# Halving the convolution's input loads: even row windows come from DRAM, odd windows are copied on chip, with buffers re-split and statistics regrouped

A Trainium2 kernel in raw Bass, reviewed for correctness before it was run.

## The reference

~~~python
import numpy as np
import jax
import jax.numpy as jnp
def _softmax(x, axis=-1):
    return jax.nn.softmax(x, axis=axis)
def _gelu(x):
    return jax.nn.gelu(x, approximate=True)
def _silu(x):
    return jax.nn.silu(x)
def _sigmoid(x):
    return jax.nn.sigmoid(x)
def _layernorm(x, axis=-1, eps=1e-5):
    m = jnp.mean(x, axis=axis, keepdims=True)
    v = jnp.var(x, axis=axis, keepdims=True)
    return (x - m) / jnp.sqrt(v + eps)
def _scatter_add(tgt, idx, src, axis=0):
    return tgt.at[idx].add(src)
def _segment_sum(src, seg, n):
    return jax.ops.segment_sum(src, seg, n)
kernel_name = 'mk_conv_seq_d1_conv_nchw32_0fd8ea'
def setup_inputs(seed: int = 0):
    np.random.seed(seed)
    _w = jnp.asarray
    def _rec_inputs():
        import jax
        import jax.numpy as jnp
        _gk = jax.random.key(seed)
        x = -7.109e-05 + 0.9999 * jax.random.normal(jax.random.fold_in(_gk, 1), (8, 32, 512, 512), jnp.float32)
        return x
    x = _rec_inputs()
    def _L0_conv_setup():
        import jax, jax.numpy as jnp
        import numpy as np
        from jax import lax
        B, CIN, COUT, H, W, K, KS = (8, 32, 32, 512, 512, 4, 3)
        EPS = 1e-05
        key = jax.random.key(seed)
        ks = jax.random.split(key, 4)
        x = jax.random.normal(ks[0], (B, CIN, H, W), jnp.float32)
        kernels = jax.random.normal(ks[1], (K, COUT, CIN, KS, KS), jnp.float32) * 0.05
        w_att = jax.random.normal(ks[2], (K, CIN), jnp.float32) * 0.1
        b_att = jax.random.normal(ks[3], (K,), jnp.float32) * 0.01
        gamma = jnp.ones((COUT,), jnp.float32)
        beta = jnp.zeros((COUT,), jnp.float32)
        return {'x': x, 'kernels': kernels, 'w_att': w_att, 'b_att': b_att, 'gamma': gamma, 'beta': beta}
    _L0_conv_all = _L0_conv_setup()
    _L0_conv_in = {k: v for k, v in _L0_conv_all.items() if k in ('kernels', 'w_att', 'b_att', 'gamma', 'beta', )}
    del _L0_conv_all
    return {
        "x": x,
        "L0_conv_kernels": _L0_conv_in["kernels"],
        "L0_conv_w_att": _L0_conv_in["w_att"],
        "L0_conv_b_att": _L0_conv_in["b_att"],
        "L0_conv_gamma": _L0_conv_in["gamma"],
        "L0_conv_beta": _L0_conv_in["beta"],
    }
def reference(x, L0_conv_kernels, L0_conv_w_att, L0_conv_b_att, L0_conv_gamma, L0_conv_beta):
    import jax
    import jax.numpy as jnp
    def _L0_conv_ref(x, kernels, w_att, b_att, gamma, beta):
        import jax, jax.numpy as jnp
        import numpy as np
        from jax import lax
        B, CIN, COUT, H, W, K, KS = (8, 32, 32, 512, 512, 4, 3)
        EPS = 1e-05
        pooled = x.mean(axis=(2, 3))
        att = jax.nn.softmax(pooled @ w_att.T + b_att, axis=1)
        k_comb = jnp.einsum('bk,koiuv->boiuv', att, kernels)
        def conv_one(xi, wi):
            return lax.conv_general_dilated(xi[None], wi, window_strides=(1, 1), padding='SAME', dimension_numbers=('NCHW', 'OIHW', 'NCHW'))[0]
        out = jax.vmap(conv_one)(x, k_comb)
        mean = out.mean(axis=(0, 2, 3))
        var = out.var(axis=(0, 2, 3))
        scale = (gamma * lax.rsqrt(var + EPS))[None, :, None, None]
        out = (out - mean[None, :, None, None]) * scale + beta[None, :, None, None]
        return jnp.maximum(out, 0.0)
    def _gn(v, G=16, eps=1e-5):
        B_, C_, H_, W_ = v.shape
        g = v.reshape(B_, G, C_ // G, H_, W_)
        m = jnp.mean(g, axis=(2, 3, 4), keepdims=True)
        s = jnp.var(g, axis=(2, 3, 4), keepdims=True)
        return ((g - m) / jnp.sqrt(s + eps)).reshape(v.shape)
    def _ln_c(v, eps=1e-6):
        m = jnp.mean(v, axis=1, keepdims=True)
        s = jnp.var(v, axis=1, keepdims=True)
        return (v - m) / jnp.sqrt(s + eps)
    def _ln_t(v, eps=1e-5):
        m = jnp.mean(v, axis=-1, keepdims=True)
        s = jnp.var(v, axis=-1, keepdims=True)
        return (v - m) / jnp.sqrt(s + eps)
    def _to_tokens(v):
        B_, C_, H_, W_ = v.shape
        return v.reshape(B_, C_, H_ * W_).transpose(0, 2, 1)
    def _from_tokens(t, like):
        B_, C_, H_, W_ = like.shape
        return t.transpose(0, 2, 1).reshape(B_, C_, H_, W_)
    x = _L0_conv_ref(x, L0_conv_kernels, L0_conv_w_att, L0_conv_b_att, L0_conv_gamma, L0_conv_beta)
    return x
_drawn_inputs = setup_inputs
def setup_inputs(seed=0):
    import zlib
    import numpy as np
    out = dict(_drawn_inputs(seed))
    spreads = {'L0_conv_gamma': (1.0, 0.2), 'L0_conv_beta': (0.0, 0.1)}
    factors = {'L0_conv_w_att': 56.985, 'L0_conv_b_att': 4.224}
    for name, (base, spread) in spreads.items():
        noise = np.random.default_rng([zlib.crc32(name.encode()), seed]).standard_normal(out[name].shape)
        drawn = base * np.exp(spread * noise) if base else spread * noise
        out[name] = jnp.asarray(drawn.astype(out[name].dtype))
    for name, factor in factors.items():
        out[name] = (out[name] * factor).astype(out[name].dtype)
    return out
~~~

## The kernel before

This version passed the check below.

~~~python
from contextlib import ExitStack
import concourse.bass as bass
from concourse import mybir
ALU = mybir.AluOpType
ACT = mybir.ActivationFunctionType
AX_X = mybir.AxisListType.X
F32 = mybir.dt.float32
F32R = mybir.dt.float32r
P = 128
EPS = 1e-5
def dynamic_conv_batchnorm_relu(
    nc: bass.Bass,
    x: bass.AP,
    kernels: bass.AP,
    w_att: bass.AP,
    b_att: bass.AP,
    gamma: bass.AP,
    beta: bass.AP,
    out: bass.AP,
):
    B, CI, H, W = x.shape
    K, CO, _, KS, _ = kernels.shape
    assert (CI, CO, KS) == (32, 32, 3) and K * CO == P
    TAPS = KS + 1
    X = W // 2
    WIN = 8
    TILES = H // (2 * WIN)
    PAIRS = 2
    G = P // CI
    ROW = 2 * (X + 3)
    ODD = X + 3
    FLAT = H * W // P
    BANK = 512
    CHUNKS = TILES * 4
    PIXELS = B * H * W
    RING2 = 4
    assert TILES % 2 == 0 and CI == TILES
    with ExitStack() as ctx:
        def sb(name, shape, dt=F32):
            return ctx.enter_context(nc.sbuf_tensor(name, shape, dt))
        def sem(name):
            return ctx.enter_context(nc.semaphore(name))
        raw = nc.dram_tensor("raw_conv", [B * TILES, CO, G, WIN, X], F32, kind="Internal").ap()
        arena = sb("arena", [P, 8, FLAT])
        x_tile = arena[:, 0:4, :].rearrange("p a n -> p (a n)").rearrange("p (s w c) -> p s w c", s=2, w=WIN)
        raw_tile = arena[:, 4:6, :].rearrange("p s (w c) -> p s w c", w=WIN)
        pool_tile = arena[:, 6:8, :]
        read_tile = arena[:, 0:4, :].rearrange("p s (r f j c) -> p s r f j c", r=2, f=2, j=2)
        norm_tile = arena[:, 4:8, :].rearrange("p s (j r c f) -> p s f r j c", j=2, r=2, f=2)
        head = sb("head", [P, 2, WIN, ROW], F32R)
        rest = sb("rest", [P, 2, WIN, ROW], F32R)
        w_head = sb("w_head", [P, TAPS, P], F32R)
        w_rest = sb("w_rest", [P, TAPS, P], F32R)
        w_sum = sb("w_sum", [P, TAPS * P])
        w_each = sb("w_each", [P, K, TAPS, CO, 2, 2])
        k_rows = sb("k_rows", [P, 2, KS, CI, G])
        k_raw = sb("k_raw", [P, CI, KS, KS])
        ident = sb("ident", [P, P])
        ones = sb("ones", [P, P])
        same_channel = sb("same_channel", [P, CO, G])
        zeros = sb("zeros", [CI, W])
        sums = sb("sums", [P, CI])
        pooled = sb("pooled", [P, CI])
        watt = sb("watt", [P, K, CI])
        batt = sb("batt", [P, K])
        prod = sb("prod", [P, K, CI])
        logit = sb("logit", [P, K])
        small = sb("small", [P, 4])
        expo = sb("expo", [P, K])
        att = sb("att", [P, K])
        stats = sb("stats", [P, CHUNKS, 6])
        triples = sb("triples", [P, B, 3])
        count = sb("count", [P, 1])
        sample_mv = sb("sample_mv", [P, 2])
        total = sb("total", [P, 2])
        fin = sb("fin", [P, 12])
        gam = sb("gam", [P, 1])
        bet = sb("bet", [P, 1])
        scale = sb("scale", [P, 1])
        shift = sb("shift", [P, 1])
        ps = ctx.enter_context(nc.psum_tensor("ps", [P, 8, BANK], F32))
        params_loaded = sem("params_loaded")
        kernels_loaded = sem("kernels_loaded")
        x_loaded = [sem(f"x_loaded{i}") for i in range(2)]
        pool_loaded = [sem(f"pool_loaded{i}") for i in range(2)]
        raw_written = [sem(f"raw_written{i}") for i in range(2)]
        read_loaded = [sem(f"read_loaded{i}") for i in range(RING2)]
        out_written = [sem(f"out_written{i}") for i in range(RING2)]
        pool_summed = sem("pool_summed")
        zeros_set = sem("zeros_set")
        consts_set = sem("consts_set")
        sel_cleared = sem("sel_cleared")
        k_rows_set = sem("k_rows_set")
        taps_turned = sem("taps_turned")
        w_each_done = sem("w_each_done")
        pool_total = sem("pool_total")
        pool_total_read = sem("pool_total_read")
        logits_ready = sem("logits_ready")
        exp_ready = sem("exp_ready")
        weights_ready = sem("weights_ready")
        att_chain = sem("att_chain")
        head_ready = sem("head_ready")
        rest_ready = sem("rest_ready")
        pair_done = sem("pair_done")
        raw_copied = sem("raw_copied")
        stats_done = sem("stats_done")
        aggr_done = sem("aggr_done")
        fin_chain = sem("fin_chain")
        mean_ready = sem("mean_ready")
        var_ready = sem("var_ready")
        dev_ready = sem("dev_ready")
        meansum_ready = sem("meansum_ready")
        varsum_ready = sem("varsum_ready")
        sqrt_ready = sem("sqrt_ready")
        scale_ready = sem("scale_ready")
        normalised = sem("normalised")
        ATT_STEPS = 6 + K
        def tiles_of_sample(eng, b, step):
            step(b, 0, 0)
            step(b, 1, 1)
            with eng.Fori(1, TILES // 2 - 1) as j:
                step(b, 2 * j, 0)
                step(b, 2 * j + 1, 1)
            step(b, TILES - 2, 0)
            step(b, TILES - 1, 1)
        def all_samples(eng, sample):
            sample(0)
            with eng.Fori(1, B - 1) as b:
                sample(b)
            sample(B - 1)
        def fixed(v):
            return isinstance(v, int)
        block = ctx.enter_context(nc.Block())
        @block.sync
        def _(sp):
            sp.dma_start(k_raw[:, :, :, :], kernels.rearrange("k o i u v -> (k o) i u v")).then_inc(kernels_loaded, 16)
            def load_pool(b, c, slot):
                src = x[bass.ds(b, 1), bass.ds(c, 1), :, :].rearrange("b c (p h) w -> (b c p) (h w)", p=P)
                sp.dma_start(pool_tile[:, slot, :], src).then_inc(pool_loaded[slot], 16)
            load_pool(0, 0, 0)
            load_pool(0, 1, 1)
            sp.dma_start(watt[:, :, :], w_att.partition_broadcast(P)).then_inc(params_loaded, 16)
            sp.dma_start(batt[:, :], b_att.partition_broadcast(P)).then_inc(params_loaded, 16)
            for g in range(G):
                for t, v in ((gam, gamma), (bet, beta)):
                    sp.dma_start(t[g:P:G, :], v.rearrange("(c o) -> c o", o=1)).then_inc(params_loaded, 16)
            def load_x(b, t, slot):
                top, bottom = fixed(t) and t == 0, fixed(t) and t == TILES - 1
                for g in range(G):
                    part = x_tile[g:P:G, slot, :, :]
                    cuts = [(0, WIN)]
                    if bottom and g == G - 1:
                        cuts = [(0, WIN - 1), (WIN - 1, WIN)]
                    if not bottom and g == 0:
                        cuts = [(0, 1), (1, WIN)]
                    for w0, w1 in cuts:
                        if (top and g == 0 and w0 == 0) or (bottom and w0 == WIN - 1):
                            src = zeros[:, :].unsqueeze(1)
                        else:
                            row = 2 * WIN * t + 2 * w0 - 1 + g
                            odd = row % 2 if fixed(row) else (g + 1) % 2
                            src = x[bass.ds(b, 1), :, bass.ds(row - odd, 2 * (w1 - w0)), :]
                            src = src.rearrange("b c (w o) x -> (b c) w o x", o=2)[:, :, odd, :]
                        sp.dma_start(part[:, w0:w1, :], src).then_inc(x_loaded[slot], 16)
            with sp.Fori(0, CI // 2 - 1) as c2:
                for slot in range(2):
                    sp.wait_ge(pool_summed, 2 * c2 + slot + 1)
                    load_pool(0, 2 * c2 + 2 + slot, slot)
            def step(b, t, slot):
                n = TILES * b + t
                if fixed(n) and n == 0:
                    sp.wait_ge(zeros_set, 1)
                if not fixed(n) or n >= 2:
                    sp.wait_ge(rest_ready, n - 1)
                load_x(b, t, slot)
                if fixed(b) and b == B - 1:
                    return
                if fixed(t) and t == TILES - 1:
                    return
                first = fixed(t) and t == 0
                for c, s in ([(0, 0), (1, 1)] if first else [(t + 1, (slot + 1) % 2)]):
                    sp.wait_ge(pool_summed, CI * (b + 1) + c - 1)
                    load_pool(b + 1, c, s)
            all_samples(sp, lambda b: tiles_of_sample(sp, b, step))
            def read(n, slot):
                for jb in range(G):
                    src = raw[bass.ds(n, 1), :, :, 2 * jb:2 * jb + 2, :].rearrange("n o q j x -> (n o) q (j x)")
                    dst = read_tile[jb:P:G, slot, :, :, :, :].rearrange("p r f j x -> p (r f) (j x)")
                    sp.dma_start(dst, src).then_inc(read_loaded[slot], 16)
            def write(b, t, slot):
                dst = out[bass.ds(b, 1), :, bass.ds(2 * WIN * t, 2 * WIN), :]
                dst = dst.rearrange("b c (q r) x -> (b c) q (r x)", q=G)
                sp.dma_start(dst, arena[:, 4 + slot, :]).then_inc(out_written[slot], 16)
            for s in range(2):
                sp.wait_ge(raw_written[s], 16 * B * TILES // 2)
            sp.wait_ge(raw_copied, PAIRS * B * TILES)
            for s in range(RING2):
                read(s, s)
            def ring(b, u, more):
                for s in range(RING2):
                    n = TILES * b + RING2 * u + s
                    sp.wait_ge(normalised, 2 * n + 2)
                    if more:
                        read(n + RING2, s)
                    write(b, RING2 * u + s, s)
            with sp.Fori(0, B - 1) as b:
                with sp.Fori(0, TILES // RING2) as u:
                    ring(b, u, True)
            with sp.Fori(0, TILES // RING2 - 1) as u:
                ring(B - 1, u, True)
            ring(B - 1, TILES // RING2 - 1, False)
            for s in range(RING2):
                sp.wait_ge(out_written[s], 16 * B * TILES // RING2)
        @block.gpsimd
        def _(pool):
            nc.gpsimd.memset(zeros[:, :], 0.0).then_inc(zeros_set, 1)
            nc.gpsimd.memset(ident[:, :], 0.0).then_inc(sel_cleared, 1)
            nc.gpsimd.memset(same_channel[:, :, :], 0.0).then_inc(sel_cleared, 1)
            nc.gpsimd.memset(ones[:, :], 1.0).then_inc(consts_set, 1)
            pool.wait_ge(sel_cleared, 2)
            nc.gpsimd.affine_select(out=ident[:, :], in_=ident[:, :], compare_op=ALU.not_equal, fill=1.0,
                                    base=0, pattern=[[-1, P]], channel_multiplier=1).then_inc(consts_set, 1)
            for off in range(G):
                pool.wait_ge(sel_cleared, 2 + off)
                nc.gpsimd.affine_select(out=same_channel[:, :, :], in_=same_channel[:, :, :],
                                        compare_op=ALU.not_equal, fill=1.0 / G, base=-off,
                                        pattern=[[-G, CO], [0, G]],
                                        channel_multiplier=1).then_inc(sel_cleared, 1)
        def split_view(t, slot):
            return t[:, slot, :, :].rearrange("p w (f c) -> p w f c", f=2)[:, :, :, 0:X]
        def x_view(slot):
            return x_tile[:, slot, :, :].rearrange("p w (c f) -> p w f c", f=2)
        @block.scalar
        def _(act):
            def sum_channel(b, c, slot):
                act.wait_ge(pool_loaded[slot], 8 * (CI * b + c - slot) + 16)
                nc.scalar.activation(pool_tile[:, slot, :], pool_tile[:, slot, :], ACT.Copy,
                                     accum_out=sums[:, bass.ds(c, 1)]).then_inc(pool_summed, 1)
            def exponentials(b):
                act.wait_ge(logits_ready, b + 1)
                nc.scalar.activation(expo[:, :], logit[:, :], ACT.Exp, bias=small[:, 0:1],
                                     accum_out=small[:, 1:2]).then_inc(exp_ready, 1)
            def split_head(b, t, slot):
                act.wait_ge(x_loaded[slot], 40 * (TILES * b + t - slot) + 80)
                nc.scalar.activation(split_view(head, slot), x_view(slot), ACT.Copy).then_inc(head_ready, 1)
            def copy_pair(n, half, slot):
                act.wait_ge(pair_done, PAIRS * n + half + 1)
                bank = 4 * slot + 2 * half
                nc.scalar.activation(raw_tile[:, slot, 4 * half:4 * half + 4, :].rearrange("p w c -> p (w c)"),
                                     ps[:, bank:bank + 2, :].rearrange("p a n -> p (a n)"),
                                     ACT.Copy).then_inc(raw_copied, 1)
            def write_raw(n, slot):
                act.wait_ge(raw_copied, PAIRS * n + PAIRS)
                dst = raw[bass.ds(n, 1), :, :, :, :].rearrange("n o q w x -> (n o q) w x")
                act.dma_start(dst, raw_tile[:, slot, :, :]).then_inc(raw_written[slot], 16)
            with act.Fori(0, CI // 2) as c2:
                for slot in range(2):
                    sum_channel(0, 2 * c2 + slot, slot)
            exponentials(0)
            split_head(0, 0, 0)
            def step(b, t, slot):
                n = TILES * b + t
                other = 1 - slot
                if not fixed(n) or n >= 1:
                    copy_pair(n - 1, 1, other)
                    write_raw(n - 1, other)
                last = fixed(n) and n == B * TILES - 1
                if not last:
                    if fixed(t) and t == TILES - 1:
                        split_head(b + 1, 0, other)
                    else:
                        split_head(b, t + 1, other)
                if not (fixed(b) and b == B - 1):
                    if fixed(t) and t == 0:
                        act.wait_ge(pool_total, b + 1)
                        sum_channel(b + 1, 0, 0)
                        sum_channel(b + 1, 1, 1)
                    elif fixed(t) and t == TILES - 1:
                        exponentials(b + 1)
                    else:
                        sum_channel(b + 1, t + 1, other)
                if not fixed(n) or n >= 2:
                    act.wait_ge(raw_written[slot], 8 * (n - slot))
                    act.wait_ge(stats_done, PAIRS * n - 2)
                copy_pair(n, 0, slot)
            all_samples(act, lambda b: tiles_of_sample(act, b, step))
            copy_pair(B * TILES - 1, 1, 1)
            write_raw(B * TILES - 1, 1)
            act.wait_ge(varsum_ready, 1)
            nc.scalar.activation(fin[:, 3:4], fin[:, 2:3], ACT.Sqrt).then_inc(sqrt_ready, 1)
            act.wait_ge(scale_ready, 1)
            def normalise(u):
                for s in range(RING2):
                    act.wait_ge(read_loaded[s], 64 * u + 64)
                    if not fixed(u):
                        act.wait_ge(out_written[s], 16 * u)
                    for f in range(2):
                        nc.scalar.activation(norm_tile[:, s, f, :, :, :], read_tile[:, s, :, f, :, :], ACT.Relu,
                                             bias=shift[:, 0:1], scale=scale[:, 0:1]).then_inc(normalised, 1)
            normalise(0)
            with act.Fori(1, B * TILES // RING2) as u:
                normalise(u)
        @block.vector
        def _(dve):
            for t in (head, rest):
                nc.vector.memset(t[:, :, :, X:ODD].bitcast(F32), 0.0).then_inc(k_rows_set, 1)
            nc.vector.memset(w_each[:, :, :, :, :, :], 0.0).then_inc(k_rows_set, 1)
            nc.vector.memset(k_rows[:, :, :, :, :], 0.0).then_inc(k_rows_set, 1)
            nc.vector.memset(triples[:, :, :], float(H * W // G)).then_inc(k_rows_set, 1)
            dve.wait_ge(kernels_loaded, 16)
            dve.wait_ge(k_rows_set, 4)
            for ro in range(2):
                nc.vector.tensor_copy(k_rows[:, ro, :, :, ro:ro + KS],
                                      k_raw[:, :, :, :].rearrange("p i u v -> p v i u")).then_inc(k_rows_set, 1)
            dve.wait_ge(taps_turned, 1)
            for ro in range(2):
                for dx in range(KS):
                    i = ro * KS + dx
                    turned = ps[:, i // 4, (i % 4) * P:(i % 4 + 1) * P].rearrange("p (k o) -> p k o", k=K)
                    for f in range(2):
                        last = nc.vector.tensor_copy(w_each[:, :, dx + f, :, ro, f], turned)
            last.then_inc(w_each_done, 1)
            def attention(b):
                k0 = ATT_STEPS * b
                dve.wait_ge(pool_total, b + 1)
                nc.vector.tensor_scalar(pooled[:, :], ps[:, 7, 0:CI], 1.0 / (H * W), None,
                                        ALU.mult).then_inc(pool_total_read, 1)
                dve.wait_ge(pool_total_read, b + 1)
                nc.vector.tensor_tensor(prod[:, :, :], watt[:, :, :],
                                        pooled[:, :].unsqueeze(1).to_broadcast([P, K, CI]),
                                        ALU.mult).then_inc(att_chain, 1)
                dve.wait_ge(att_chain, k0 + 1)
                nc.vector.tensor_reduce(logit[:, :], prod[:, :, :], AX_X, ALU.add).then_inc(att_chain, 1)
                dve.wait_ge(att_chain, k0 + 2)
                nc.vector.tensor_tensor(logit[:, :], logit[:, :], batt[:, :], ALU.add).then_inc(att_chain, 1)
                dve.wait_ge(att_chain, k0 + 3)
                nc.vector.tensor_reduce(small[:, 2:3], logit[:, :], AX_X, ALU.max).then_inc(att_chain, 1)
                dve.wait_ge(att_chain, k0 + 4)
                nc.vector.tensor_scalar(small[:, 0:1], small[:, 2:3], -1.0, None, ALU.mult).then_inc(logits_ready, 1)
            def combine(b):
                k0 = ATT_STEPS * b
                dve.wait_ge(exp_ready, b + 1)
                nc.vector.reciprocal(small[:, 3:4], small[:, 1:2]).then_inc(att_chain, 1)
                dve.wait_ge(att_chain, k0 + 5)
                nc.vector.tensor_scalar(att[:, :], expo[:, :], small[:, 3:4], None, ALU.mult).then_inc(att_chain, 1)
                dve.wait_ge(att_chain, k0 + 6)
                for k in range(K):
                    one = w_each[:, k, :, :, :, :].rearrange("p s o r f -> p (s o r f)")
                    if k == 0:
                        last = nc.vector.tensor_scalar(w_sum[:, :], one, att[:, 0:1], None, ALU.mult)
                    else:
                        last = nc.vector.scalar_tensor_tensor(out=w_sum[:, :], in0=one, scalar=att[:, k:k + 1],
                                                              in1=w_sum[:, :], op0=ALU.mult, op1=ALU.add)
                    last.then_inc(att_chain, 1)
                    dve.wait_ge(att_chain, k0 + 7 + k)
            def split_weights(b):
                flat = w_head[:, :, :].rearrange("p s m -> p (s m)")
                if not fixed(b) or b > 0:
                    dve.wait_ge(pair_done, PAIRS * TILES * b)
                nc.vector.tensor_copy(flat, w_sum[:, :]).then_inc(weights_ready, 1)
                dve.wait_ge(weights_ready, 2 * b + 1)
                nc.vector.tensor_tensor(w_rest[:, :, :].rearrange("p s m -> p (s m)"), w_sum[:, :],
                                        flat.bitcast(F32), ALU.subtract).then_inc(weights_ready, 1)
            def split_rest(n, slot):
                dve.wait_ge(head_ready, n + 1)
                nc.vector.tensor_tensor(split_view(rest, slot), x_view(slot), split_view(head, slot).bitcast(F32),
                                        ALU.subtract).then_inc(rest_ready, 1)
            def pair_stats(n, t, half, slot):
                dve.wait_ge(raw_copied, PAIRS * n + half + 1)
                for a in range(2):
                    last = nc.vector.bn_stats(stats[:, bass.ds(4 * t + 2 * half + a, 1), :].rearrange("p o s -> p (o s)"),
                                              raw_tile[:, slot, 4 * half + 2 * a:4 * half + 2 * a + 2, :]
                                              .rearrange("p w c -> p (w c)"))
                last.then_inc(stats_done, 1)
            def aggregate(b):
                dve.wait_ge(stats_done, PAIRS * TILES * (b + 1))
                nc.vector.memset(count[:, :], float(H * W // G))
                nc.vector.bn_aggr(sample_mv[:, :], stats[:, :, :].rearrange("p c s -> p (c s)")).then_inc(aggr_done, 1)
                dve.wait_ge(aggr_done, 3 * b + 1)
                one = triples[:, bass.ds(b, 1), :].rearrange("p o s -> p (o s)")
                nc.vector.tensor_copy(one[:, 1:2], sample_mv[:, 0:1]).then_inc(aggr_done, 1)
                nc.vector.tensor_scalar(one[:, 2:3], sample_mv[:, 1:2], float(H * W // G), None,
                                        ALU.mult).then_inc(aggr_done, 1)
                dve.wait_ge(aggr_done, 3 * b + 3)
            dve.wait_ge(params_loaded, 16 * 10)
            attention(0)
            combine(0)
            split_weights(0)
            split_rest(0, 0)
            def step(b, t, slot):
                n = TILES * b + t
                other = 1 - slot
                last_sample = fixed(b) and b == B - 1
                final = fixed(t) and t == TILES - 1
                if final and not last_sample:
                    attention(b + 1)
                if fixed(t) and t == 0:
                    if not fixed(b) or b > 0:
                        pair_stats(n - 1, TILES - 1, 1, other)
                        aggregate(b - 1)
                else:
                    pair_stats(n - 1, t - 1, 1, other)
                if not (final and last_sample):
                    split_rest(n + 1, other)
                if final and not last_sample:
                    combine(b + 1)
                pair_stats(n, t, 0, slot)
                if final and not last_sample:
                    split_weights(b + 1)
            all_samples(dve, lambda b: tiles_of_sample(dve, b, step))
            pair_stats(B * TILES - 1, TILES - 1, 1, 1)
            aggregate(B - 1)
            chain = [0]
            def link(ins):
                chain[0] += 1
                ins.then_inc(fin_chain, 1)
                dve.wait_ge(fin_chain, chain[0])
            nc.vector.bn_aggr(total[:, :], triples[:, :, :].rearrange("p b s -> p (b s)")).then_inc(mean_ready, 1)
            dve.wait_ge(meansum_ready, 1)
            link(nc.vector.tensor_copy(fin[:, 0:1], ps[:, 0, 0:1]))
            link(nc.vector.tensor_tensor(fin[:, 4:5], total[:, 0:1], fin[:, 0:1], ALU.subtract))
            link(nc.vector.tensor_tensor(fin[:, 5:6], fin[:, 4:5], fin[:, 4:5], ALU.mult))
            nc.vector.tensor_tensor(fin[:, 1:2], fin[:, 5:6], total[:, 1:2], ALU.add).then_inc(dev_ready, 1)
            dve.wait_ge(var_ready, 1)
            nc.vector.tensor_scalar(fin[:, 2:3], ps[:, 1, 0:1], EPS, None, ALU.add).then_inc(varsum_ready, 1)
            dve.wait_ge(sqrt_ready, 1)
            link(nc.vector.reciprocal(fin[:, 6:7], fin[:, 3:4]))
            link(nc.vector.tensor_tensor(fin[:, 7:8], fin[:, 6:7], fin[:, 6:7], ALU.mult))
            link(nc.vector.tensor_tensor(fin[:, 8:9], fin[:, 7:8], fin[:, 2:3], ALU.mult))
            link(nc.vector.tensor_scalar(fin[:, 9:10], fin[:, 8:9], -0.5, 1.5, ALU.mult, ALU.add))
            link(nc.vector.tensor_tensor(fin[:, 10:11], fin[:, 9:10], fin[:, 6:7], ALU.mult))
            link(nc.vector.tensor_tensor(scale[:, :], fin[:, 10:11], gam[:, :], ALU.mult))
            link(nc.vector.tensor_tensor(fin[:, 11:12], scale[:, :], fin[:, 0:1], ALU.mult))
            nc.vector.tensor_tensor(shift[:, :], bet[:, :], fin[:, 11:12], ALU.subtract).then_inc(scale_ready, 1)
        @block.tensor
        def _(pe):
            pe.wait_ge(k_rows_set, 7)
            pe.wait_ge(consts_set, 2)
            for ro in range(2):
                for dx in range(KS):
                    i = ro * KS + dx
                    rows = k_rows[:, ro, dx, :, :].rearrange("p i g -> p (i g)")
                    last = nc.tensor.matmul(ps[:, i // 4, (i % 4) * P:(i % 4 + 1) * P], rows, ident[:, :],
                                            start=True, stop=True)
            last.then_inc(taps_turned, 1)
            def total_pool(b):
                pe.wait_ge(pool_summed, CI * (b + 1))
                nc.tensor.matmul(ps[:, 7, 0:CI], ones[:, :], sums[:, :], start=True, stop=True).then_inc(pool_total, 1)
            total_pool(0)
            def step(b, t, slot):
                n = TILES * b + t
                if not fixed(n) or n >= 2:
                    pe.wait_ge(raw_copied, PAIRS * n - 2)
                if fixed(t) and t == 0:
                    pe.wait_ge(weights_ready, 2 * b + 2)
                last_tile = fixed(t) and t == TILES - 1
                if last_tile and not (fixed(b) and b == B - 1):
                    total_pool(b + 1)
                if fixed(n) and n == 1:
                    pe.wait_ge(pool_total_read, 1)
                pe.wait_ge(head_ready, n + 1)
                for bank in range(4):
                    if bank == 3 and last_tile and not (fixed(b) and b == B - 1):
                        pe.wait_ge(pool_total_read, b + 2)
                    for i, (w, part) in enumerate(((w_head, head), (w_rest, head), (w_head, rest))):
                        if i == 2 and bank == 0:
                            pe.wait_ge(rest_ready, n + 1)
                        for s in range(TAPS):
                            at = (ODD - 1, 0, ODD, 1)[s]
                            last = nc.tensor.matmul(ps[:, 4 * slot + bank, :], w[:, s, :],
                                                    part[:, slot, 2 * bank:2 * bank + 2, at:at + X],
                                                    start=(i == 0 and s == 0), stop=(i == 2 and s == TAPS - 1))
                    if bank % 2:
                        last.then_inc(pair_done, 1)
            all_samples(pe, lambda b: tiles_of_sample(pe, b, step))
            pe.wait_ge(sel_cleared, 6)
            pe.wait_ge(mean_ready, 1)
            pe.wait_ge(raw_copied, PAIRS * B * TILES)
            sel = same_channel[:, :, :].rearrange("p c g -> p (c g)")
            nc.tensor.matmul(ps[:, 0, 0:1], sel, total[:, 0:1], start=True, stop=True).then_inc(meansum_ready, 1)
            pe.wait_ge(dev_ready, 1)
            nc.tensor.matmul(ps[:, 1, 0:1], sel, fin[:, 1:2], start=True, stop=True).then_inc(var_ready, 1)
_INS = ['x', 'L0_conv_kernels', 'L0_conv_w_att', 'L0_conv_b_att', 'L0_conv_gamma', 'L0_conv_beta']
def kernel(**inputs):
    import numpy as _np
    import concourse.bacc as _bacc
    from concourse import mybir as _mybir
    from concourse.bass_utils import run_bass_kernel_spmd as _run
    nc = _bacc.Bacc("TRN2", target_bir_lowering=False, num_devices=1)
    arrays, args = {}, []
    for name in _INS:
        a = _np.ascontiguousarray(inputs[name])
        arrays[f"in_{name}_dram"] = a
        args.append(nc.dram_tensor(f"in_{name}_dram", a.shape, _mybir.dt.from_np(a.dtype), kind="ExternalInput").ap())
    shape = inputs['x'].shape[:1] + (inputs['L0_conv_kernels'].shape[1],) + inputs['x'].shape[2:]
    args.append(nc.dram_tensor("out_dram", shape, _mybir.dt.float32, kind="ExternalOutput").ap())
    dynamic_conv_batchnorm_relu(nc, *args)
    r = _run(nc, [arrays], core_ids=[0])
    return r.results[0]["out_dram"]
~~~

## The change

Overlapping four-row windows used to fetch every input row about twice. The new version puts the four window rows in four blocks of 32 partitions and loads only the even windows plus one extra half window. ScalarE and VectorE then build the odd windows by copying 64-partition halves of the rounded `head` and `rest` tiles. `x_tile` and `read_tile` get buffers of their own, the first sample's pooling gets four slots, and the first reads of the raw convolution can start before the last raw writes finish.

~~~diff
--- before.py
+++ after.py
@@ -24,8 +24,9 @@
     TAPS = KS + 1
     X = W // 2
     WIN = 8
     TILES = H // (2 * WIN)
+    LOADED = WIN // 2 + 1
     PAIRS = 2
     G = P // CI
     ROW = 2 * (X + 3)
     ODD = X + 3
@@ -40,21 +41,20 @@
             return ctx.enter_context(nc.sbuf_tensor(name, shape, dt))
         def sem(name):
             return ctx.enter_context(nc.semaphore(name))
         raw = nc.dram_tensor("raw_conv", [B * TILES, CO, G, WIN, X], F32, kind="Internal").ap()
-        arena = sb("arena", [P, 8, FLAT])
-        x_tile = arena[:, 0:4, :].rearrange("p a n -> p (a n)").rearrange("p (s w c) -> p s w c", s=2, w=WIN)
-        raw_tile = arena[:, 4:6, :].rearrange("p s (w c) -> p s w c", w=WIN)
-        pool_tile = arena[:, 6:8, :]
-        read_tile = arena[:, 0:4, :].rearrange("p s (r f j c) -> p s r f j c", r=2, f=2, j=2)
-        norm_tile = arena[:, 4:8, :].rearrange("p s (j r c f) -> p s f r j c", j=2, r=2, f=2)
-        head = sb("head", [P, 2, WIN, ROW], F32R)
-        rest = sb("rest", [P, 2, WIN, ROW], F32R)
+        arena = sb("arena", [P, 4, FLAT])
+        raw_tile = arena[:, 0:2, :].rearrange("p s (w c) -> p s w c", w=WIN)
+        norm_tile = arena[:, :, :].rearrange("p s (j r c f) -> p s f r j c", j=2, r=2, f=2)
+        x_tile = sb("x_tile", [P, 2, LOADED, W])
+        read_tile = sb("read_tile", [P, RING2, 2, 2, 2, X])
+        head = sb("head", [P, 2, WIN + 1, ROW], F32R)
+        rest = sb("rest", [P, 2, WIN + 1, ROW], F32R)
         w_head = sb("w_head", [P, TAPS, P], F32R)
         w_rest = sb("w_rest", [P, TAPS, P], F32R)
         w_sum = sb("w_sum", [P, TAPS * P])
         w_each = sb("w_each", [P, K, TAPS, CO, 2, 2])
-        k_rows = sb("k_rows", [P, 2, KS, CI, G])
+        k_rows = sb("k_rows", [P, 2, KS, G, CI])
         k_raw = sb("k_raw", [P, CI, KS, KS])
         ident = sb("ident", [P, P])
         ones = sb("ones", [P, P])
         same_channel = sb("same_channel", [P, CO, G])
@@ -80,8 +80,9 @@
         shift = sb("shift", [P, 1])
         ps = ctx.enter_context(nc.psum_tensor("ps", [P, 8, BANK], F32))
         params_loaded = sem("params_loaded")
         kernels_loaded = sem("kernels_loaded")
+        first_loaded = [sem(f"first_loaded{i}") for i in range(4)]
         x_loaded = [sem(f"x_loaded{i}") for i in range(2)]
         pool_loaded = [sem(f"pool_loaded{i}") for i in range(2)]
         raw_written = [sem(f"raw_written{i}") for i in range(2)]
         read_loaded = [sem(f"read_loaded{i}") for i in range(RING2)]
@@ -100,8 +101,11 @@
         weights_ready = sem("weights_ready")
         att_chain = sem("att_chain")
         head_ready = sem("head_ready")
         rest_ready = sem("rest_ready")
+        odd_head_low_ready = sem("odd_head_low_ready")
+        odd_head_up_ready = sem("odd_head_up_ready")
+        odd_rest_ready = sem("odd_rest_ready")
         pair_done = sem("pair_done")
         raw_copied = sem("raw_copied")
         stats_done = sem("stats_done")
         aggr_done = sem("aggr_done")
@@ -133,44 +137,43 @@
         block = ctx.enter_context(nc.Block())
         @block.sync
         def _(sp):
             sp.dma_start(k_raw[:, :, :, :], kernels.rearrange("k o i u v -> (k o) i u v")).then_inc(kernels_loaded, 16)
-            def load_pool(b, c, slot):
+            def load_channel(b, c, slot, signal):
                 src = x[bass.ds(b, 1), bass.ds(c, 1), :, :].rearrange("b c (p h) w -> (b c p) (h w)", p=P)
-                sp.dma_start(pool_tile[:, slot, :], src).then_inc(pool_loaded[slot], 16)
-            load_pool(0, 0, 0)
-            load_pool(0, 1, 1)
+                sp.dma_start(arena[:, slot, :], src).then_inc(signal, 16)
+            for c in range(4):
+                load_channel(0, c, c, first_loaded[c])
             sp.dma_start(watt[:, :, :], w_att.partition_broadcast(P)).then_inc(params_loaded, 16)
             sp.dma_start(batt[:, :], b_att.partition_broadcast(P)).then_inc(params_loaded, 16)
             for g in range(G):
                 for t, v in ((gam, gamma), (bet, beta)):
                     sp.dma_start(t[g:P:G, :], v.rearrange("(c o) -> c o", o=1)).then_inc(params_loaded, 16)
             def load_x(b, t, slot):
                 top, bottom = fixed(t) and t == 0, fixed(t) and t == TILES - 1
                 for g in range(G):
-                    part = x_tile[g:P:G, slot, :, :]
-                    cuts = [(0, WIN)]
-                    if bottom and g == G - 1:
-                        cuts = [(0, WIN - 1), (WIN - 1, WIN)]
+                    cuts = [(0, LOADED if g < 2 else LOADED - 1)]
+                    if bottom and g == 1:
+                        cuts = [(0, LOADED - 1), (LOADED - 1, LOADED)]
                     if not bottom and g == 0:
-                        cuts = [(0, 1), (1, WIN)]
-                    for w0, w1 in cuts:
-                        if (top and g == 0 and w0 == 0) or (bottom and w0 == WIN - 1):
+                        cuts = [(0, 1), (1, LOADED)]
+                    for v0, v1 in cuts:
+                        dst = x_tile[g * CI:(g + 1) * CI, slot, v0:v1, :]
+                        if (top and g == 0 and v0 == 0) or (bottom and g == 1 and v0 == LOADED - 1):
                             src = zeros[:, :].unsqueeze(1)
                         else:
-                            row = 2 * WIN * t + 2 * w0 - 1 + g
-                            odd = row % 2 if fixed(row) else (g + 1) % 2
-                            src = x[bass.ds(b, 1), :, bass.ds(row - odd, 2 * (w1 - w0)), :]
-                            src = src.rearrange("b c (w o) x -> (b c) w o x", o=2)[:, :, odd, :]
-                        sp.dma_start(part[:, w0:w1, :], src).then_inc(x_loaded[slot], 16)
-            with sp.Fori(0, CI // 2 - 1) as c2:
-                for slot in range(2):
-                    sp.wait_ge(pool_summed, 2 * c2 + slot + 1)
-                    load_pool(0, 2 * c2 + 2 + slot, slot)
+                            at = 2 * WIN * t + 4 * v0 - (4 if g == 0 else 0)
+                            src = x[bass.ds(b, 1), :, bass.ds(at, 4 * (v1 - v0)), :]
+                            src = src.rearrange("b c (v o) x -> (b c) v o x", o=4)[:, :, (g - 1) % 4, :]
+                        sp.dma_start(dst, src).then_inc(x_loaded[slot], 16)
+            with sp.Fori(1, CI // 4) as u:
+                for s in range(4):
+                    sp.wait_ge(pool_summed, 4 * u + s - 3)
+                    load_channel(0, 4 * u + s, s, first_loaded[s])
             def step(b, t, slot):
                 n = TILES * b + t
                 if fixed(n) and n == 0:
-                    sp.wait_ge(zeros_set, 1)
+                    sp.wait_ge(zeros_set, 2)
                 if not fixed(n) or n >= 2:
                     sp.wait_ge(rest_ready, n - 1)
                 load_x(b, t, slot)
                 if fixed(b) and b == B - 1:
@@ -179,9 +182,9 @@
                     return
                 first = fixed(t) and t == 0
                 for c, s in ([(0, 0), (1, 1)] if first else [(t + 1, (slot + 1) % 2)]):
                     sp.wait_ge(pool_summed, CI * (b + 1) + c - 1)
-                    load_pool(b + 1, c, s)
+                    load_channel(b + 1, c, 2 + s, pool_loaded[s])
             all_samples(sp, lambda b: tiles_of_sample(sp, b, step))
             def read(n, slot):
                 for jb in range(G):
                     src = raw[bass.ds(n, 1), :, :, 2 * jb:2 * jb + 2, :].rearrange("n o q j x -> (n o) q (j x)")
@@ -189,14 +192,15 @@
                     sp.dma_start(dst, src).then_inc(read_loaded[slot], 16)
             def write(b, t, slot):
                 dst = out[bass.ds(b, 1), :, bass.ds(2 * WIN * t, 2 * WIN), :]
                 dst = dst.rearrange("b c (q r) x -> (b c) q (r x)", q=G)
-                sp.dma_start(dst, arena[:, 4 + slot, :]).then_inc(out_written[slot], 16)
+                sp.dma_start(dst, arena[:, slot, :]).then_inc(out_written[slot], 16)
+            for s in range(2):
+                sp.wait_ge(raw_written[s], 16 * RING2 // 2)
+            for s in range(RING2):
+                read(s, s)
             for s in range(2):
                 sp.wait_ge(raw_written[s], 16 * B * TILES // 2)
-            sp.wait_ge(raw_copied, PAIRS * B * TILES)
-            for s in range(RING2):
-                read(s, s)
             def ring(b, u, more):
                 for s in range(RING2):
                     n = TILES * b + RING2 * u + s
                     sp.wait_ge(normalised, 2 * n + 2)
@@ -213,8 +217,10 @@
                 sp.wait_ge(out_written[s], 16 * B * TILES // RING2)
         @block.gpsimd
         def _(pool):
             nc.gpsimd.memset(zeros[:, :], 0.0).then_inc(zeros_set, 1)
+            nc.gpsimd.memset(x_tile[2 * CI:P, :, LOADED - 1, :], 0.0).then_inc(zeros_set, 1)
+            pool.wait_ge(zeros_set, 2)
             nc.gpsimd.memset(ident[:, :], 0.0).then_inc(sel_cleared, 1)
             nc.gpsimd.memset(same_channel[:, :, :], 0.0).then_inc(sel_cleared, 1)
             nc.gpsimd.memset(ones[:, :], 1.0).then_inc(consts_set, 1)
             pool.wait_ge(sel_cleared, 2)
@@ -226,24 +232,34 @@
                                         compare_op=ALU.not_equal, fill=1.0 / G, base=-off,
                                         pattern=[[-G, CO], [0, G]],
                                         channel_multiplier=1).then_inc(sel_cleared, 1)
         def split_view(t, slot):
-            return t[:, slot, :, :].rearrange("p w (f c) -> p w f c", f=2)[:, :, :, 0:X]
+            return t[:, slot, 0:WIN + 1:2, :].rearrange("p w (f c) -> p w f c", f=2)[:, :, :, 0:X]
         def x_view(slot):
             return x_tile[:, slot, :, :].rearrange("p w (c f) -> p w f c", f=2)
+        def upper_of_odd(t, slot):
+            return t[2 * CI:P, slot, 1:WIN:2, :], t[0:2 * CI, slot, 2:WIN + 1:2, :].bitcast(F32)
+        def lower_of_odd(t, slot):
+            return t[0:2 * CI, slot, 1:WIN:2, :], t[2 * CI:P, slot, 0:WIN:2, :].bitcast(F32)
         @block.scalar
         def _(act):
-            def sum_channel(b, c, slot):
-                act.wait_ge(pool_loaded[slot], 8 * (CI * b + c - slot) + 16)
-                nc.scalar.activation(pool_tile[:, slot, :], pool_tile[:, slot, :], ACT.Copy,
+            def sum_channel(c, slot):
+                nc.scalar.activation(arena[:, slot, :], arena[:, slot, :], ACT.Copy,
                                      accum_out=sums[:, bass.ds(c, 1)]).then_inc(pool_summed, 1)
+            def sum_next(b, c, s):
+                act.wait_ge(pool_loaded[s], 8 * (CI * (b - 1) + c - s) + 16)
+                sum_channel(c, 2 + s)
             def exponentials(b):
                 act.wait_ge(logits_ready, b + 1)
                 nc.scalar.activation(expo[:, :], logit[:, :], ACT.Exp, bias=small[:, 0:1],
                                      accum_out=small[:, 1:2]).then_inc(exp_ready, 1)
             def split_head(b, t, slot):
                 act.wait_ge(x_loaded[slot], 40 * (TILES * b + t - slot) + 80)
                 nc.scalar.activation(split_view(head, slot), x_view(slot), ACT.Copy).then_inc(head_ready, 1)
+            def copy_head(n, slot):
+                act.wait_ge(head_ready, n + 1)
+                to, of = lower_of_odd(head, slot)
+                nc.scalar.activation(to, of, ACT.Copy).then_inc(odd_head_low_ready, 1)
             def copy_pair(n, half, slot):
                 act.wait_ge(pair_done, PAIRS * n + half + 1)
                 bank = 4 * slot + 2 * half
                 nc.scalar.activation(raw_tile[:, slot, 4 * half:4 * half + 4, :].rearrange("p w c -> p (w c)"),
@@ -252,13 +268,16 @@
             def write_raw(n, slot):
                 act.wait_ge(raw_copied, PAIRS * n + PAIRS)
                 dst = raw[bass.ds(n, 1), :, :, :, :].rearrange("n o q w x -> (n o q) w x")
                 act.dma_start(dst, raw_tile[:, slot, :, :]).then_inc(raw_written[slot], 16)
-            with act.Fori(0, CI // 2) as c2:
-                for slot in range(2):
-                    sum_channel(0, 2 * c2 + slot, slot)
+            with act.Fori(0, CI // 4) as u:
+                for s in range(4):
+                    act.wait_ge(first_loaded[s], 16 * u + 16)
+                    sum_channel(4 * u + s, s)
             exponentials(0)
+            act.wait_ge(zeros_set, 2)
             split_head(0, 0, 0)
+            copy_head(0, 0)
             def step(b, t, slot):
                 n = TILES * b + t
                 other = 1 - slot
                 if not fixed(n) or n >= 1:
@@ -269,21 +288,24 @@
                     if fixed(t) and t == TILES - 1:
                         split_head(b + 1, 0, other)
                     else:
                         split_head(b, t + 1, other)
-                if not (fixed(b) and b == B - 1):
-                    if fixed(t) and t == 0:
-                        act.wait_ge(pool_total, b + 1)
-                        sum_channel(b + 1, 0, 0)
-                        sum_channel(b + 1, 1, 1)
-                    elif fixed(t) and t == TILES - 1:
-                        exponentials(b + 1)
-                    else:
-                        sum_channel(b + 1, t + 1, other)
+                    copy_head(n + 1, other)
+                pool_next(b, t, other)
                 if not fixed(n) or n >= 2:
                     act.wait_ge(raw_written[slot], 8 * (n - slot))
                     act.wait_ge(stats_done, PAIRS * n - 2)
                 copy_pair(n, 0, slot)
+            def pool_next(b, t, other):
+                if not (fixed(b) and b == B - 1):
+                    if fixed(t) and t == 0:
+                        act.wait_ge(pool_total, b + 1)
+                        sum_next(b + 1, 0, 0)
+                        sum_next(b + 1, 1, 1)
+                    elif fixed(t) and t == TILES - 1:
+                        exponentials(b + 1)
+                    else:
+                        sum_next(b + 1, t + 1, other)
             all_samples(act, lambda b: tiles_of_sample(act, b, step))
             copy_pair(B * TILES - 1, 1, 1)
             write_raw(B * TILES - 1, 1)
             act.wait_ge(varsum_ready, 1)
@@ -293,8 +315,10 @@
                 for s in range(RING2):
                     act.wait_ge(read_loaded[s], 64 * u + 64)
                     if not fixed(u):
                         act.wait_ge(out_written[s], 16 * u)
+                    elif s < 2:
+                        act.wait_ge(raw_written[s], 16 * B * TILES // 2)
                     for f in range(2):
                         nc.scalar.activation(norm_tile[:, s, f, :, :, :], read_tile[:, s, :, f, :, :], ACT.Relu,
                                              bias=shift[:, 0:1], scale=scale[:, 0:1]).then_inc(normalised, 1)
             normalise(0)
@@ -302,17 +326,18 @@
                 normalise(u)
         @block.vector
         def _(dve):
             for t in (head, rest):
-                nc.vector.memset(t[:, :, :, X:ODD].bitcast(F32), 0.0).then_inc(k_rows_set, 1)
+                pads = t[:, :, :, :].rearrange("p s w (f c) -> p (s w) f c", f=2)[:, :, :, X:]
+                nc.vector.memset(pads.bitcast(F32), 0.0).then_inc(k_rows_set, 1)
             nc.vector.memset(w_each[:, :, :, :, :, :], 0.0).then_inc(k_rows_set, 1)
             nc.vector.memset(k_rows[:, :, :, :, :], 0.0).then_inc(k_rows_set, 1)
             nc.vector.memset(triples[:, :, :], float(H * W // G)).then_inc(k_rows_set, 1)
             dve.wait_ge(kernels_loaded, 16)
             dve.wait_ge(k_rows_set, 4)
             for ro in range(2):
-                nc.vector.tensor_copy(k_rows[:, ro, :, :, ro:ro + KS],
-                                      k_raw[:, :, :, :].rearrange("p i u v -> p v i u")).then_inc(k_rows_set, 1)
+                nc.vector.tensor_copy(k_rows[:, ro, :, ro:ro + KS, :],
+                                      k_raw[:, :, :, :].rearrange("p i u v -> p v u i")).then_inc(k_rows_set, 1)
             dve.wait_ge(taps_turned, 1)
             for ro in range(2):
                 for dx in range(KS):
                     i = ro * KS + dx
@@ -364,15 +389,25 @@
             def split_rest(n, slot):
                 dve.wait_ge(head_ready, n + 1)
                 nc.vector.tensor_tensor(split_view(rest, slot), x_view(slot), split_view(head, slot).bitcast(F32),
                                         ALU.subtract).then_inc(rest_ready, 1)
+            def copy_odd(n, slot):
+                to, of = upper_of_odd(head, slot)
+                nc.vector.tensor_copy(to, of).then_inc(odd_head_up_ready, 1)
+                dve.wait_ge(rest_ready, n + 1)
+                for half in (lower_of_odd, upper_of_odd):
+                    to, of = half(rest, slot)
+                    nc.vector.tensor_copy(to, of).then_inc(odd_rest_ready, 1)
             def pair_stats(n, t, half, slot):
                 dve.wait_ge(raw_copied, PAIRS * n + half + 1)
                 for a in range(2):
                     last = nc.vector.bn_stats(stats[:, bass.ds(4 * t + 2 * half + a, 1), :].rearrange("p o s -> p (o s)"),
                                               raw_tile[:, slot, 4 * half + 2 * a:4 * half + 2 * a + 2, :]
                                               .rearrange("p w c -> p (w c)"))
                 last.then_inc(stats_done, 1)
+            def tile_stats(n, t, slot):
+                for half in range(PAIRS):
+                    pair_stats(n, t, half, slot)
             def aggregate(b):
                 dve.wait_ge(stats_done, PAIRS * TILES * (b + 1))
                 nc.vector.memset(count[:, :], float(H * W // G))
                 nc.vector.bn_aggr(sample_mv[:, :], stats[:, :, :].rearrange("p c s -> p (c s)")).then_inc(aggr_done, 1)
@@ -386,8 +421,9 @@
             attention(0)
             combine(0)
             split_weights(0)
             split_rest(0, 0)
+            copy_odd(0, 0)
             def step(b, t, slot):
                 n = TILES * b + t
                 other = 1 - slot
                 last_sample = fixed(b) and b == B - 1
@@ -395,21 +431,20 @@
                 if final and not last_sample:
                     attention(b + 1)
                 if fixed(t) and t == 0:
                     if not fixed(b) or b > 0:
-                        pair_stats(n - 1, TILES - 1, 1, other)
+                        tile_stats(n - 1, TILES - 1, other)
                         aggregate(b - 1)
                 else:
-                    pair_stats(n - 1, t - 1, 1, other)
+                    tile_stats(n - 1, t - 1, other)
                 if not (final and last_sample):
                     split_rest(n + 1, other)
+                    copy_odd(n + 1, other)
                 if final and not last_sample:
                     combine(b + 1)
-                pair_stats(n, t, 0, slot)
-                if final and not last_sample:
                     split_weights(b + 1)
             all_samples(dve, lambda b: tiles_of_sample(dve, b, step))
-            pair_stats(B * TILES - 1, TILES - 1, 1, 1)
+            tile_stats(B * TILES - 1, TILES - 1, 1)
             aggregate(B - 1)
             chain = [0]
             def link(ins):
                 chain[0] += 1
@@ -438,9 +473,9 @@
             pe.wait_ge(consts_set, 2)
             for ro in range(2):
                 for dx in range(KS):
                     i = ro * KS + dx
-                    rows = k_rows[:, ro, dx, :, :].rearrange("p i g -> p (i g)")
+                    rows = k_rows[:, ro, dx, :, :].rearrange("p g i -> p (g i)")
                     last = nc.tensor.matmul(ps[:, i // 4, (i % 4) * P:(i % 4 + 1) * P], rows, ident[:, :],
                                             start=True, stop=True)
             last.then_inc(taps_turned, 1)
             def total_pool(b):
@@ -457,15 +492,16 @@
                 if last_tile and not (fixed(b) and b == B - 1):
                     total_pool(b + 1)
                 if fixed(n) and n == 1:
                     pe.wait_ge(pool_total_read, 1)
-                pe.wait_ge(head_ready, n + 1)
+                pe.wait_ge(odd_head_low_ready, n + 1)
+                pe.wait_ge(odd_head_up_ready, n + 1)
                 for bank in range(4):
                     if bank == 3 and last_tile and not (fixed(b) and b == B - 1):
                         pe.wait_ge(pool_total_read, b + 2)
                     for i, (w, part) in enumerate(((w_head, head), (w_rest, head), (w_head, rest))):
                         if i == 2 and bank == 0:
-                            pe.wait_ge(rest_ready, n + 1)
+                            pe.wait_ge(odd_rest_ready, 2 * n + 2)
                         for s in range(TAPS):
                             at = (ODD - 1, 0, ODD, 1)[s]
                             last = nc.tensor.matmul(ps[:, 4 * slot + bank, :], w[:, s, :],
                                                     part[:, slot, 2 * bank:2 * bank + 2, at:at + X],
~~~

## The check

The check is the build for the chip, then a run in the instruction-level simulator with its race detector on. The run must end, and the outputs must be finite and agree with the reference within bounds. The ways it can end:

A. it passes
B. a data race: two accesses to the same memory (SBUF, PSUM or DRAM) that nothing orders, a PSUM bank conflict among them
C. a semaphore race: a wait that different increments can meet, or an increment or clear that is not ordered with a wait and can change what the wait sees
D. deadlock or hang: instructions wait on each other for ever, whether the build finds the cycle, the simulator stops, or the run times out
E. NaN or inf turns up in an output or on the way
F. wrong values: finite, but they differ from the reference by more than the check allows
G. a read of memory that was never written or still holds another tile's data, or an access out of bounds
H. the build refuses the kernel: no space, an operand or instruction that the hardware rules do not allow, or a check of the builder such as low-precision accumulation
I. the chip stops the program with an error

## The review, before the run

**Window geometry.** Partition is now `g*32+i`, and even window `2v` holds rows `16t+4v-1+g`. `at = 2*WIN*t + 4*v0 - (4 if g == 0 else 0)` with row `(g - 1) % 4` gives `at+3` for g=0 and offsets 0, 1, 2 for g=1..3, all correct.
- Odd window `2v+1` needs `4v+1..4v+4`. These are the upper half of window `2v` and the lower half of `2v+2`, exactly what `lower_of_odd` and `upper_of_odd` take.
- Bounds hold. For t=31, g=0 reads 492..511; g=1 is cut at v=4 and takes zeros. For t≤30, g=1 ends at 500 or lower.
- The weights follow: `k_rows` is `[.., G, CI]`, filled at `ro:ro + KS` and flattened `(g i)`.

**Uninitialised reads.** `x_view` reads five windows on all partitions, but g≥2 loads only four. The GpSimd memset of `x_tile[2 * CI:P, :, LOADED - 1, :]` covers the rest. SP and ACT wait `zeros_set` 2, and DVE follows through `head_ready`. The odd copies move whole 518-column rows. The pad memset now covers columns 256..258 and 515..517 of all nine windows, and reaches ACT through `logits_ready`.

**`x_loaded`.** Every tile issues five DMAs, with 2+1+1+1 normally and 1+2+1+1 at the bottom. That is 80, matching `40 * (n - slot) + 80`.

**`head` and `rest`.**
- ACT copies after `head_ready`. DVE copies `head` after the same semaphore and `rest` after its own `rest_ready` wait.
- PE waits for `odd_head_low_ready` and `odd_head_up_ready` at n+1 and `odd_rest_ready` at 2n+2. There are one, one and two increments per tile.
- Reuse: `split_head(n+1)` follows `copy_pair(n-1,1)`, so PE has finished tile n-1. PE had itself waited for every copy of that tile.
- DVE rewrites after `tile_stats(n-1)`, which waits `raw_copied` 2n.
- The concurrent ACT and DVE copies touch disjoint bytes: different halves, or odd against even windows.

**Arena reuse.**
- Slots 0 and 1 hold pooling data, then `raw_tile`. `copy_pair(0,0)` waits on PE, which waited for `pool_summed` 32.
- Channels 30 and 31 use slots 2 and 3. The waits for 31 and 32 before sample 1's loads fit.
- `pool_loaded` now starts at sample 1, and `CI * (b - 1)` starts its first wait at 16.
- For the `first_loaded` loads, `4 * u + s - 3` is the `pool_summed` count after the same slot's previous channel.
- `normalise(0)` waits for all raw writes (2048) before touching slots 0 and 1. The final statistics chain orders the older ACT and DVE accesses.

**Early raw reads.** SP waits `raw_written` 32 on both parities, meaning tiles 0..3. ACT waits for 32 before issuing that parity's third write, so later increments cannot meet this wait early. Writes still in flight go to other rows of `raw`, and `read_tile` is a separate buffer. Later reads wait for 2048.

**Deadlock.** `copy_pair(n,0)` wants `stats_done` 2n-2, delivered in DVE step n-1. That step needs `raw_copied` 2n-2 from the start of ACT step n-1. On the final tile, `attention` waits for PE's `total_pool`, which depends on ACT step n-1. `split_weights` waits for PE tile n, whose copies DVE made in step n-1. No cycle appears. `aggregate` sees 64 `stats_done` increments per sample.

**Build rules and space.**
- SBUF comes to about 187 kB per partition, below the usable size given in the Trainium skill (SBUF page), about 208 KiB.
- The cross-partition copies have one tensor input, start at 0 or 64, and cover 64 partitions. The two-input hang on the skill's VectorE page needs two SBUF inputs in different quadrants; `split_rest` starts both at partition 0.
- Copies write F32R from an F32 view of already rounded data, so they change no value. Tap offsets and PSUM banks are unchanged.

**Least trust.** The interleaved odd/even copies running on ACT and DVE together, and the raw reads during raw writes, both need the race detector to track exact regions. The earlier version's concurrent `g:P:G` DMAs and overlapping `out` writes already depended on that.

A 86%, B 4%, C 1%, D 2%, E 1%, F 3%, G 1%, H 2%, I 0%

Forecast: A

## The result

The version passed the check.

## An earlier try

An earlier version of this change failed with a semaphore race:

~~~text
SemaphoreRace: Activation (I-1069) increments semaphore 135:odd_head_ready from 3 to 4 and is not ordered after PE (I-2439)'s wait for it >= 2, which can be met by DVE (I-1719) (incremented it to 2) and also by this update: on hardware the wait may pass after either.
~~~

From that version to this one:

~~~diff
--- before.py
+++ after.py
@@ -102,7 +102,8 @@
         att_chain = sem("att_chain")
         head_ready = sem("head_ready")
         rest_ready = sem("rest_ready")
-        odd_head_ready = sem("odd_head_ready")
+        odd_head_low_ready = sem("odd_head_low_ready")
+        odd_head_up_ready = sem("odd_head_up_ready")
         odd_rest_ready = sem("odd_rest_ready")
         pair_done = sem("pair_done")
         raw_copied = sem("raw_copied")
@@ -193,6 +194,8 @@
                 dst = out[bass.ds(b, 1), :, bass.ds(2 * WIN * t, 2 * WIN), :]
                 dst = dst.rearrange("b c (q r) x -> (b c) q (r x)", q=G)
                 sp.dma_start(dst, arena[:, slot, :]).then_inc(out_written[slot], 16)
+            for s in range(2):
+                sp.wait_ge(raw_written[s], 16 * RING2 // 2)
             for s in range(RING2):
                 read(s, s)
             for s in range(2):
@@ -255,7 +258,7 @@
             def copy_head(n, slot):
                 act.wait_ge(head_ready, n + 1)
                 to, of = lower_of_odd(head, slot)
-                nc.scalar.activation(to, of, ACT.Copy).then_inc(odd_head_ready, 1)
+                nc.scalar.activation(to, of, ACT.Copy).then_inc(odd_head_low_ready, 1)
             def copy_pair(n, half, slot):
                 act.wait_ge(pair_done, PAIRS * n + half + 1)
                 bank = 4 * slot + 2 * half
@@ -313,6 +316,8 @@
                     act.wait_ge(read_loaded[s], 64 * u + 64)
                     if not fixed(u):
                         act.wait_ge(out_written[s], 16 * u)
+                    elif s < 2:
+                        act.wait_ge(raw_written[s], 16 * B * TILES // 2)
                     for f in range(2):
                         nc.scalar.activation(norm_tile[:, s, f, :, :, :], read_tile[:, s, :, f, :, :], ACT.Relu,
                                              bias=shift[:, 0:1], scale=scale[:, 0:1]).then_inc(normalised, 1)
@@ -387,7 +392,7 @@
                                         ALU.subtract).then_inc(rest_ready, 1)
             def copy_odd(n, slot):
                 to, of = upper_of_odd(head, slot)
-                nc.vector.tensor_copy(to, of).then_inc(odd_head_ready, 1)
+                nc.vector.tensor_copy(to, of).then_inc(odd_head_up_ready, 1)
                 dve.wait_ge(rest_ready, n + 1)
                 for half in (lower_of_odd, upper_of_odd):
                     to, of = half(rest, slot)
@@ -488,7 +493,8 @@
                     total_pool(b + 1)
                 if fixed(n) and n == 1:
                     pe.wait_ge(pool_total_read, 1)
-                pe.wait_ge(odd_head_ready, 2 * n + 2)
+                pe.wait_ge(odd_head_low_ready, n + 1)
+                pe.wait_ge(odd_head_up_ready, n + 1)
                 for bank in range(4):
                     if bank == 3 and last_tile and not (fixed(b) and b == B - 1):
                         pe.wait_ge(pool_total_read, b + 2)
~~~

## Why

**Odd windows of `head`: two writers, one reader.** The earlier try decides this place. ACT's `copy_head` writes partitions 0..63 of the odd windows and DVE's `copy_odd` writes 64..127. In that try both incremented `odd_head_ready`, and PE waited for `2 * n + 2`.

For tile 0, PE's wait is for 2. In code order ACT issues `copy_head(0, 0)`, then in step 0 `copy_head(1, 1)`, and only then `copy_pair(0, 0, 0)`, its first wait for a convolution tile from PE. Nothing makes tile 1's ACT copy wait for DVE's tile 0 copy. Two ACT increments could therefore reach 2 while the upper half of tile 0's odd windows was still unwritten.

The tool's "from 3 to 4" is that tile 1 copy. ACT's tile 2 copy follows `copy_pair(0, 1, 0)`, and DVE's needs `head_ready` 3. So only four increments, two from each engine, can come before PE finishes tile 0.

Now `odd_head_low_ready` has ACT alone and `odd_head_up_ready` has DVE alone. One engine's compute increments come in its own order, so `n + 1` means tile n's copy. `odd_rest_ready` keeps `2 * n + 2` safely, because both its increments per tile come from DVE.

**Reuse of `head` and `rest`.** ACT's `split_head` for tile n+1 follows `copy_pair(n - 1, 1, other)`, so PE has finished the tile that held that slot. DVE follows `tile_stats(n - 1, t - 1, other)`, whose last wait is `raw_copied` 2n, and that implies the same. PE had itself waited for every copy, so no copy of the old tile is still running. The simultaneous ACT and DVE copies touch different partition halves or windows of different parity.

**Arena slots 0 and 1 at the end.** SP now issues the first four reads before its wait for all raw writes, so `read_loaded` no longer proves that the last writes have left `raw_tile`. Tiles 254 and 255 can still be read by DMA from slots 0 and 1, which `normalise(0)` overwrites. ACT's last in-loop waits reach only tiles 252 and 253.

The line that orders them is `act.wait_ge(raw_written[s], 16 * B * TILES // 2)`, which is 2048 for each parity. By the code, leaving it out would allow a data race. That was not run: the earlier try lacked the line, but its one reported fault was the semaphore.

**Early raw reads.** SP's wait for 32 on each parity covers tiles 0..3. ACT waits for 32 before it issues the third write of a parity, so no later increment can meet the wait early. By the code the order already held: SP's final `rest_ready` wait leads back through `head_ready` to ACT's own `raw_written` waits. Whether the detector needed the added wait is not settled.

**Initialised reads.** `x_view` reads five windows on all 128 partitions, while blocks 2 and 3 load four. The GpSimd memset fills the gap before `act.wait_ge(zeros_set, 2)`. No matmul or odd copy uses those values; without the memset the read would be of unwritten memory (not run).

Columns 515..517, now in `pads`, would likewise be read unwritten without their memset. The taps end at column 514, but the odd copies move whole rows.

**Counts.** Each tile issues five `x_loaded` DMAs, at the bottom tile too. `copy_pair(n, 0, slot)` wants `stats_done` 2n-2, exactly the statistics of tiles 0..n-2. The matching values also confirm the row offsets and the `(g i)` weight order.

## On a chip

No run on a chip is shown. The simulator pass does not settle whether fewer input loads pay for the added copies, and no timing is shown. By the Trainium skill's page on DMA, only a DMA's full semaphore increment proves that its data has landed; the code's DMA waits use full counts for each slot.

## The review in hindsight

The forecast was right. The step at the deciding place was "There are one, one and two increments per tile" set against PE's waits, together with the reuse chain through `copy_pair(n-1,1)` and `raw_copied` 2n. It also noted that `normalise(0)` waits for all raw writes before touching slots 0 and 1.

One real gap: the review matched counts on the odd-window semaphores without saying that each has a single incrementing engine. Matching counts alone would equally have passed the earlier try, where two increments per tile met a wait for `2 * n + 2`. It did apply the needed test, whether a later increment can meet the wait early, to `raw_written`.

Its least trust went to exact region tracking in the race detector, while the earlier try failed on the semaphore between ACT, DVE and PE.

## What to carry to other kernels

When two engines each do half of a job for one reader, check more than the total count. Ask whether the faster engine's next increment can stand in for the slower engine's missing one; if nothing orders them, give each engine its own semaphore. When a wait is moved later so that loads can start early, list what that wait also protected, such as a staging buffer still being read by a DMA, and restore that order at the new writer.
